# A change to a kernel

A Trainium2 kernel in raw Bass. Each change is traced through the code before it is run; then its result is given, and at the end why.

## The inputs

From the reference program:

~~~python
kernel_name = 'mk_sandwich_d1_jaxref_r4_9dda8c'
~~~

The reference program's inputs, by name, type and shape:

~~~text
L0_attn_x: float32 [1, 4096, 256]
L0_attn_ln1_g: float32 [256]
L0_attn_ln1_b: float32 [256]
L0_attn_ln2_g: float32 [256]
L0_attn_ln2_b: float32 [256]
L0_attn_att_mix_k: float32 [1, 1, 256]
L0_attn_att_mix_v: float32 [1, 1, 256]
L0_attn_att_mix_r: float32 [1, 1, 256]
L0_attn_time_decay: float32 [256]
L0_attn_time_first: float32 [256]
L0_attn_Wk: float32 [256, 256]
L0_attn_Wv: float32 [256, 256]
L0_attn_Wr: float32 [256, 256]
L0_attn_Wo: float32 [256, 256]
L0_attn_ffn_mix_k: float32 [1, 1, 256]
L0_attn_ffn_mix_r: float32 [1, 1, 256]
L0_attn_Wk_ffn: float32 [1024, 256]
L0_attn_Wr_ffn: float32 [256, 256]
L0_attn_Wv_ffn: float32 [256, 1024]
L0_ffn_w1s: float32 [256, 1024]
L0_ffn_w2s: float32 [256, 1024]
L0_ffn_w3s: float32 [1024, 256]
L0_ffn_W1: float32 [8, 256, 1024]
L0_ffn_W2: float32 [8, 256, 1024]
L0_ffn_W3: float32 [8, 1024, 256]
L0_ffn_Wg: float32 [256, 8]
~~~

## The kernel

This version passes the check below. Parts that the changes do not touch are left out, as marked.

~~~python
from contextlib import ExitStack
import concourse.bass as bass
from concourse import mybir
F32 = mybir.dt.float32
F16 = mybir.dt.float16
I32 = mybir.dt.int32
U32 = mybir.dt.uint32
ALU = mybir.AluOpType
ACT = mybir.ActivationFunctionType
AX = mybir.AxisListType
P = 128
T = 4096
C = 256
CT = C // P
F = 1024
FT = F // P
E = 8
CH = 256
TT = CH // P
NC = T // CH
NS = (T + E * (P - 1)) // P
REGION = T + CH + P
PART = C + 4
ROW = 3 * PART
SHARED, X1, ID, OFF, XF = 0, PART, 2 * PART, 2 * PART + 1, 2 * PART + 4
# ... lines 26 to 29 left out
PIECE = CT * F
# ... lines 31 to 33 left out
def wait(eng, sem, value):
    if not isinstance(value, int) or value > 0:
        eng.wait_ge(sem, value)
def build(nc, a):
    ctx = ExitStack()
    with ctx:
        def sb(name, shape, dt=F32):
            return ctx.enter_context(nc.sbuf_tensor(name, [P] + list(shape), dt))
        def ps(name, shape):
            return ctx.enter_context(nc.psum_tensor(name, [P] + list(shape), F32))
        sems = {}
        def S(name):
            if name not in sems:
                sems[name] = ctx.enter_context(nc.semaphore(name))
            return sems[name]
        w_split = nc.dram_tensor("w_split", (E, P, 3, 2, PIECE), F16).ap()
        routed_rows = nc.dram_tensor("routed_rows", (E * REGION, ROW), F32).ap()
        small = {n: sb("w_" + n, [2, CT, C], F16) for n in ("k", "v", "r", "fr")}
        w_o = sb("w_o", [CT, C])
        w_fk = sb("w_fk", [2, CT, F], F16)
        w_fv = sb("w_fv", [FT, C])
        w_gate = sb("w_gate", [2, CT, E], F16)
        arena = sb("arena", [16 * PIECE], F16)
        raw = [arena[:, b * 2 * PIECE:(b + 1) * 2 * PIECE].bitcast(F32) for b in range(3)]
        cut = [arena[:, b * 2 * PIECE:(b + 1) * 2 * PIECE].rearrange("p (h n) -> p h n", h=2) for b in (3, 4)]
        shared_w = arena[:, 10 * PIECE:].rearrange("p (m h n) -> p m h n", m=3, h=2)
        expert_w = [arena[:, b * 6 * PIECE:(b + 1) * 6 * PIECE].rearrange("p (m h n) -> p m h n", m=3, h=2)
                    for b in range(2)]
        ident = sb("ident", [P])
        G1, B1, G2, B2, MK, MV, MR, FK, FR, TIME_DECAY, TIME_FIRST, DECAY, MINUS_FIRST, MINUS_DECAY, COLUMNS = range(15)
        vec = sb("vec", [COLUMNS, CT])
        neg_decay = sb("neg_decay", [CT, CH])
        neg_half = sb("neg_half", [TT])
        eps = sb("eps", [TT])
        eps_ws = sb("eps_ws", [TT])
        ws = sb("ws", [TT])
        zero = sb("zero", [TT])
        iota_e = sb("iota_e", [E])
        iota_s = sb("iota_s", [NS, E])
        region_row = sb("region_row", [TT, E])
        below = sb("below", [P], F16)
        ones = sb("ones", [P], F16)
        tok = [TT, C]
        chan = [CT, CH]
        x_in = sb("x_in", tok)
        x_res = sb("x_res", tok)
        normed = [sb(f"normed{b}", tok) for b in range(2)]
        spread = [sb(f"spread{b}", [TT]) for b in range(2)]
        normed2 = sb("normed2", tok)
        xnT = [sb(f"xnT{b}", [CT, CH + 1]) for b in range(2)]
        xn2T = [sb(f"xn2T{b}", [CT, CH + 1]) for b in range(2)]
        delta = sb("delta", chan)
        delta2 = sb("delta2", chan)
        mixed = [sb(f"mixed{m}", chan) for m in range(3)]
        mix_s = [sb(f"mix_s{m}", [2] + chan, F16) for m in range(3)]
        mix2_s = [sb(f"mix2_s{m}", [2] + chan, F16) for m in range(2)]
        val = sb("val", chan)
        er = sb("er", chan)
        state = sb("state", [3, CT, CH + 1])
        top, aa, bb = (state[:, n] for n in range(3))
        dist = sb("dist", chan)
        den, now = mixed[0:2]
        ex = sb("ex", [4, CT, CH])
# ... lines 97 to 103 stand in the diff
        sh_s = sb("sh_s", [2, FT, CH], F16)
        rows = [sb(f"rows{b}", [TT, ROW]) for b in range(2)]
        xf_s = sb("xf_s", [2] + chan, F16)
        gu = [sb(f"gu{b}", [2, CH]) for b in range(GUS)]
        stats = [sb(f"stats{n}", [TT, 6]) for n in range(4)]
        mv = [sb(f"mv{n}", [TT, 2]) for n in range(4)]
        inv = [sb(f"inv{n}", [8, TT]) for n in range(4)]
        logit = sb("logit", [TT, E])
        best = sb("best", [TT, 8])
        best_at = sb("best_at", [TT, 8], U32)
        best_f = sb("best_f", [TT])
        onehot = sb("onehot", [TT, E], F16)
        next_row = sb("next_row", [TT, E])
        place = sb("place", [TT, E])
        row_f = sb("row_f", [TT])
        row_of = [sb(f"row_of{b}", [TT], U32) for b in range(2)]
        part_of = sb("part_of", [3, TT], U32)
        part_f = sb("part_f", [3, TT])
        hold_dve = sb("hold_dve", [1])
        hold_pool = sb("hold_pool", [1])
        warm = sb("warm", [1])
        expert_row = sb("expert_row", [4, E])
        expert_int = sb("expert_int", [2, E], I32)
        end_at = sb("end_at", [E], I32)
        ones_row = sb("ones_row", [E])
        slot_f = sb("slot_f", [3, NS])
        behind, skipped = (b.rearrange("p k n -> p (k n)")[:, 0:NS * E].rearrange("p (s e) -> p s e", e=E)
                           for b in (er, val))
        slot_expert = sb("slot_expert", [NS], I32)
        slot_row = sb("slot_row", [NS], I32)
        slot_x = [normed[0][:, 0, :], normed2[:, 0, :]]
        slot_rest = [rows[b][:, 1, 0:OFF + 1] for b in range(2)]
        slot_xs = [mix_s[b][:, :, :, 0:P] for b in range(2)]
        slot_g = [ex[:, b].rearrange("p k n -> p (k n)") for b in range(2)]
        slot_h = [kf_s[:, :, :, b * P:(b + 1) * P] for b in range(2)]
        slot_sum = [normed[1][:, b, :] for b in range(2)]
        slot_out = [normed[0][:, 1, :], normed2[:, 1, :]]
        slot_id = [row_of[b][:, 0:1] for b in range(2)]
        tp = [ps(f"tp{b}", [CT, CH]) for b in range(2)]
        up = [ps(f"up{b}", [2, CH]) for b in range(4)]
        yp = [ps(f"yp{b}", tok) for b in range(2)]
        x_tok = a["x"].rearrange("o (c t p) d -> (o c) p t d", c=NC, p=P)
        out_rows = a["out"].rearrange("o t d -> (o t) d")
        def tiles(w):
            return w.rearrange("(k p) n -> p k n", p=P)
        def flat(w):
            return w[:, :, :, :].rearrange("p h k n -> p h (k n)")
        pieces = [(tiles(a[n]), CT, C, flat(small[w]))
                  for n, w in (("kT", "k"), ("vT", "v"), ("rT", "r"), ("frT", "fr"))]
        pieces.append((tiles(a["gate"]), CT, E, flat(w_gate)))
        pieces.append((tiles(a["fkT"]), CT, F, flat(w_fk)))
        for m, n in enumerate(("w1s", "w2s", "w3s")):
            pieces.append((tiles(a[n]), (CT, CT, FT)[m], (F, F, C)[m], shared_w[:, m]))
        N_OWN = len(pieces)
        NEEDS_KVR, NEEDS_FFN, NEEDS_SHARED = 3, 6, 8
        OWN_HI = {(-2, 0): (0, 3), (-1, 2): (3, 4), (0, 0): (4, 6), (0, 2): (6, 7), (1, 2): (7, 9)}
        OWN_LO = {(-2, 0): (0, 3), (-1, 1): (3, 4), (1, 3): (4, 6), (1, 4): (6, 7), (2, 3): (7, 8), (2, 0): (8, 9)}
        OWN_LOADS = {(-1, 0): (4, 6), (0, 0): (6, 7), (0, 1): (8, 9), (1, 1): (7, 8)}
        OWN_BUFFER = [0, 1, 2, 4, 0, 1, 3, 1, 4]
        own_raw = raw + [c.rearrange("p h n -> p (h n)").bitcast(F32) for c in cut]
        def own_pieces(when, i, part=0):
            return range(*when.get((i, part), (0, 0))) if isinstance(i, int) else ()
        def early_piece(i, p, h):
            return [(h - 1, 0 if p == 0 else 2)] if not isinstance(i, int) or 0 <= h - 1 < E else []
        def late_piece(i, p, h):
            return [(h - 1, 1)] if p == 0 and (not isinstance(i, int) or 0 <= h - 1 < E) else []
        def last_late(i, p, h):
            return late_piece(i - 1, 1 - p, h + p - 1) if not at_step(i, NC + 1) else []
        def late_now(i, p, h):
            return late_piece(i, p, h) if at_step(i, NC) else []
        def own_in_raw(b, until=N_OWN):
            return OWN_BUFFER[:until].count(b)
        def on(c):
            return not isinstance(c, int) or 0 <= c < NC
        def at_step(i, n):
            return isinstance(i, int) and i == n
        def chunk_steps(eng, step):
            turns = (NC - 6) // 2 - 1
            for i in range(-1, 6):
                step(i, i % 2, i // 2)
            with eng.Fori(0, turns) as turn:
                step(2 * turn + 6, 0, turn + 3)
                step(2 * turn + 7, 1, turn + 3)
            for i in range(6 + 2 * turns, NC + 2):
                step(i, i % 2, i // 2)
        def slot_steps(eng, step, first=-1):
            turns = (NS - 7) // 2
            for j in range(first, 4):
                step(j, j % 2, j // 2)
            with eng.Fori(0, turns) as turn:
                step(2 * turn + 4, 0, turn + 2)
                step(2 * turn + 5, 1, turn + 2)
            for j in range(4 + 2 * turns, NS + 2):
                step(j, j % 2, j // 2)
        def is_slot(j):
            return not isinstance(j, int) or 0 <= j < NS
        block = ctx.enter_context(nc.Block())
        E_KEEP, E_DECAY, E_NOW, E_OLD = range(4)
        @block.sync
        def _(sp):
            def load_own(n):
                src, k, width, _ = pieces[n]
                b = OWN_BUFFER[n]
                if b in OWN_BUFFER[:n]:
                    sp.wait_ge(S("piece_lo"), max(o for o in range(n) if OWN_BUFFER[o] == b) + 1)
                sp.dma_start(own_raw[b][:, 0:k * width].rearrange("p (k n) -> p k n", k=k),
                             src).then_inc(S(f"piece_in{b}"), 16)
            def load_expert(e, m):
                src = tiles(a[("W1", "W2", "W3")[m]][bass.ds(e, 1)].rearrange("e k n -> (e k) n"))
                if isinstance(e, int) and e == 0:
                    sp.wait_ge(S("piece_lo"), max(n for n in range(N_OWN) if OWN_BUFFER[n] == m) + 1)
                wait(sp, S(f"expert_lo{m}"), e)
                sp.dma_start(raw[m].rearrange("p (k n) -> p k n", k=(CT, CT, FT)[m]),
                             src).then_inc(S(f"piece_in{m}"), 16)
            def store_expert(e, m):
                wait(sp, S(f"expert_lo{m}"), e + 1)
                sp.dma_start(w_split[bass.ds(e, 1), :, m], cut[m % 2]).then_inc(S(f"expert_out{m}"), 16)
            sp.dma_start(x_in[:], x_tok[0]).then_inc(S("x_in"), 16)
            for n in range(3):
                load_own(n)
            sp.dma_start(w_o[:], tiles(a["oT"])).then_inc(S("o_in"), 16)
            load_own(3)
            sp.dma_start(w_fv[:], tiles(a["fvT"])).then_inc(S("fv_in"), 16)
# ... lines 227 to 235 stand in the diff
                return half(w_split[bass.ds(e, 1), :, 0:2].rearrange("e p m h n -> (e p) m h n"), part)
            def likely_slots():
                sp.wait_ge(S("scattered1"), 16 * TT * (NC // 2 - 1))
                for m in range(3):
                    sp.wait_ge(S(f"expert_lo{m}"), E)
                    sp.wait_ge(S(f"expert_out{m}"), 16 * (E - 1))
                for part in range(2):
# ... lines 243 to 253 stand in the diff
                sp.wait_ge(S("zeroed"), 16 * E)
                for b in range(2):
                    sp.wait_ge(S(f"scattered{b}"), 16 * TT * (NC // 2 - b))
                for n in range(2):
# ... lines 258 to 267 stand in the diff
                        load_own(n)
                if on(i - 1):
                    wait(sp, S("x1"), TT * (i - 1))
                    sp.dma_start(x_res[:], x_tok[bass.ds(i - 1, 1)]).then_inc(S("x_res"), 16)
                if on(i + 2):
                    wait(sp, S("normed"), TT * (i + 2))
                    sp.dma_start(x_in[:], x_tok[bass.ds(i + 2, 1)]).then_inc(S("x_in"), 16)
                for e, m in early_piece(i + 1, 1 - p, h + p) + late_piece(i + 1, 1 - p, h + p):
                    load_expert(e, m)
                for e, m in early_piece(i, p, h) + last_late(i, p, h) + late_now(i, p, h):
                    store_expert(e, m)
                if at_step(i, NC + 1):
                    likely_slots()
                    zeros_at_ends()
                    first_slots()
            chunk_steps(sp, step)
        def three(pe, out, stat, mov, first, last):
            pe.matmul(out, stat(0), mov(0), start=first, stop=False)
            pe.matmul(out, stat(0), mov(1), start=False, stop=False)
            return pe.matmul(out, stat(1), mov(0), start=False, stop=last)
        @block.tensor
        def _(pe):
            def transposes(bank, src, done):
                for t in range(TT):
                    for k in range(CT):
                        m = pe.transpose(bank[:, k, t * P:(t + 1) * P], src[:, t, k * P:(k + 1) * P], ident[:])
                m.then_inc(S(done), 1)
            def channel_major(bank, weights, x, done):
                for j in range(2):
                    for k in range(CT):
                        m = three(pe, bank[:, j, :], lambda s: weights(j, s, k), lambda s: x[:, s, k, :],
                                  k == 0, k == CT - 1)
                m.then_inc(S(done), 1)
            def token_major(bank, x, w, tiles, done, ready=None):
                for t in range(TT):
                    for k in range(tiles):
                        if ready and t == 0 and k % 2 == 0:
                            ready(k // 2)
                        m = three(pe, bank[:, t, :], lambda s: x[:, s, k, t * P:(t + 1) * P],
                                  lambda s: w(s, k), k == 0, k == tiles - 1)
                m.then_inc(S(done), 1)
            def slot_step(j, b, h):
                if is_slot(j + 1):
                    wait(pe, S(f"slot_x_in{1 - b}"), 16 * (h + b + 1))
                    wait(pe, S("slot_x_lo"), j)
                    for k in range(CT):
                        m = pe.transpose(tp[1 - b][:, k, 0:P], slot_x[1 - b][:, k * P:(k + 1) * P], ident[:])
                    m.then_inc(S("slot_t"), 1)
# ... lines 316 to 322 stand in the diff
                                f = q * FT // 2 + g
                                for k in range(CT):
                                    mm = three(pe, up[2 * q + m][:].rearrange("p k n -> p (k n)")[:, g * P:(g + 1) * P],
                                               lambda s: expert_w[b][:, m, s, k * F + f * P:k * F + (f + 1) * P],
                                               lambda s: slot_xs[b][:, s, k, :], k == 0, k == CT - 1)
                        mm.then_inc(S("slot_up"), 1)
                if is_slot(j - 1):
                    wait(pe, S(f"slot_w2_{1 - b}"), 16 * (h + 2 * b))
                    wait(pe, S("slot_h_lo"), 2 * j)
                    wait(pe, S("slot_sum"), j - 2)
                    if at_step(j, 2):
                        pe.wait_ge(S("y_sh"), NC)
                    for f in range(FT):
                        mm = three(pe, yp[1 - b][:, 0, :], lambda s: slot_h[1 - b][:, s, f, :],
                                   lambda s: expert_w[1 - b][:, 2, s, f * C:(f + 1) * C], f == 0, f == FT - 1)
                    mm.then_inc(S("slot_dn"), 1)
            pe.wait_ge(S("ident"), 2)
            def step(i, p, h):
                c0, c1, c2, c3 = i, i - 1, i - 2, i - 3
                def projection(m):
                    if not on(c0):
                        return
                    name = ("k", "v", "r")[m]
                    w = small[name]
                    if at_step(i, 0) and m == 0:
                        pe.wait_ge(S("piece_lo"), NEEDS_KVR)
                    wait(pe, S("mix_lo"), 3 * c0 + m + 1)
                    if on(c2 - 1):
                        wait(pe, S(("gu", "gelu", "gu")[m]), PAIRS * c2 - (1, 0, 0)[m])
                    elif on(c1 - 1):
                        wait(pe, S("relu"), 4 * c1 - 2 + m)
                    elif on(c0 - 1):
                        wait(pe, S(("dist", "val", "er")[m]), c0)
                    channel_major(up[m], lambda j, s, k: w[:, s, k, j * P:(j + 1) * P], mix_s[m], name + "_mm")
                def transpose_normed2():
                    if on(c1):
                        wait(pe, S("normed2"), TT * (c1 + 1))
                        wait(pe, S("xnT"), CT * (c0 + 1) if on(c0) else CT * NC)
                        transposes(tp[1], normed2, "t2_mm")
                def transpose_xf(c, b):
                    if on(c):
                        wait(pe, S("xf"), TT * (c + 1))
                        wait(pe, S("placed"), c)
                        transposes(tp[0], rows[b][:, :, XF:XF + C], "t4_mm")
                def transpose_next():
                    if on(i + 1):
                        wait(pe, S("normed"), TT * (i + 2))
                        wait(pe, S("xn2T"), CT * c0)
                        transposes(tp[1], normed[1 - p], "t0_mm")
                def gate():
                    if not on(c2):
                        return
                    if at_step(i, 2):
                        pe.wait_ge(S("piece_lo"), NEEDS_SHARED)
                    wait(pe, S("xf_lo"), c2 + 1)
                    for t in range(TT):
                        for k in range(CT):
                            m = three(pe, tp[0][:, 0, t * E:(t + 1) * E],
                                      lambda s: xf_s[:, s, k, t * P:(t + 1) * P],
                                      lambda s: w_gate[:, s, k, :], k == 0, k == CT - 1)
                    m.then_inc(S("gate_mm"), 1)
                def ranks(c):
# ... lines 385 to 457 left out
                def channel_mix_down(q):
# ... lines 459 to 467 left out
                    if q == 3:
                        for f in range(FT):
                            m = pe.matmul(yp[1][:, 1, :], kf[:, f, P:CH], w_fv[:, f, :], start=(f == 0),
# ... lines 471 to 552 left out
        def _(act):
            act.dma_start(vec[:, 0:DECAY, :], a["columns"]).then_inc(S("vec_in"), 16)
            def own_hi(n):
                _, k, width, dst = pieces[n]
# ... lines 557 to 571 left out
            def channel_norm(dst, bank, g, b, c, mm, done, mixes, n_mix, halo):
# ... lines 573 to 575 left out
                for k in range(CT):
                    act.activation(dst[:, k, 1:CH + 1], bank[:, k, :], ACT.Identity, bias=vec[:, b, k:k + 1],
# ... lines 578 to 599 left out
            def step(i, p, h):
# ... lines 601 to 613 left out
                def above(pair):
                    if on(c0):
                        wait(act, S("dist"), c0 + 1)
                        wait(act, S("num"), c0)
                        for n, v, sign in ABOVE[2 * pair:2 * pair + 2]:
                            for k in range(CT):
                                act.activation(ex[:, n, k, :], dist[:, k, :], ACT.Relu, bias=vec[:, v, k:k + 1],
                                               scale=sign / WS).then_inc(S("above"), 1)
                def exps(pair):
                    if on(c0):
                        n = 2 * pair
                        wait(act, S("above"), 8 * c0 + 2 * n + 4)
                        act.activation(ex[:, n:n + 2], ex[:, n:n + 2], ACT.Exp, scale=-1.0).then_inc(S("exps"), 1)
                def xn2T_norm():
                    if on(c1):
                        channel_norm(xn2T[1 - p], tp[1], G2, B2, c1, "t2_mm", "xn2T", "mix2", 2, "halo2")
                def xnT_norm():
                    if on(i + 1):
                        channel_norm(xnT[1 - p], tp[1], G1, B1, i + 1, "t0_mm", "xnT", "mix", 3, "halo")
                def xf_hi(c):
                    if on(c):
                        wait(act, S("t4_mm"), c + 1)
                        wait(act, S("sh_up_mm"), PAIRS * c)
                        act.activation(xf_s[:, 0], tp[0][:], ACT.Copy).then_inc(S("xf_hi"), 1)
                def mix2_hi(m):
                    if on(c1):
                        wait(act, S("fk_mm"), 4 * c1)
                        wait(act, S("r2_mm"), c1)
                        wait(act, S("mix2"), CT * (2 * c1 + 2 - m))
                        act.activation(mix2_s[m][:, 0], mixed2[m][:], ACT.Copy).then_inc(S("mix2_hi"), 1)
                def relu_up(q):
                    if on(c1):
                        n = 4 * c1 + q
                        wait(act, S("fk_mm"), n + 1)
                        wait(act, S("kf"), n - 1)
                        act.activation(relu_k[q % 2][:], up[(11 + q) % 4][:], ACT.Relu,
                                       scale=1 / WS).then_inc(S("relu"), 1)
                def square(q):
                    if on(c1):
                        n = 4 * c1 + q
                        wait(act, S("relu"), n + 1)
                        wait(act, S("fv_mm"), c1)
                        act.activation(kf[:, 2 * q:2 * q + 2, :], relu_k[q % 2][:], ACT.Square).then_inc(S("kf"), 1)
                def sigmoid():
                    if on(c1):
                        wait(act, S("r2_mm"), c1 + 1)
                        wait(act, S("x1"), TT * c1)
                        act.activation(gate_r[:], yp[0][:], ACT.Tanh, scale=0.5 / WS).then_inc(S("sig"), 1)
                def gelu(g):
                    if on(c2):
                        wait(act, S("sh_gate_mm"), PAIRS * c2 + g + 1)
                        wait(act, S("sh_lo"), PAIRS * c2 + g + 1 - GUS)
                        act.activation(gu[g % GUS][:], up[(3 + 2 * g) % 4][:], ACT.Gelu,
                                       scale=1 / WS).then_inc(S("gelu"), 1)
                def sh_hi(g):
                    if on(c2):
                        wait(act, S("gu"), PAIRS * c2 + g + 1)
                        wait(act, S("sh_dn_mm"), c2)
                        act.activation(sh_s[:, 0, 2 * g:2 * g + 2, :], gu[g % GUS][:],
                                       ACT.Copy).then_inc(S("sh_hi"), 1)
                def mix_hi(m):
                    if on(i + 1):
                        wait(act, S("mix"), CT * (3 * (i + 1) + m + 1))
                        wait(act, S(("k", "v", "r")[m] + "_mm"), i + 1)
                        act.activation(mix_s[m][:, 0], mixed[m][:], ACT.Copy).then_inc(S("mix_hi"), 1)
                def ln2():
                    if on(c0):
                        wait(act, S("inv1"), c0 + 1)
                        wait(act, S("t2_mm"), c0)
                        normalized(normed2, x2, 1, 1, 7, "normed2")
                def xf(c, b):
                    if on(c):
                        wait(act, S("inv3"), c + 1)
                        normalized(rows[b][:, :, XF:XF + C], rows[b][:, :, X1:X1 + C], 3, 1, 7, "xf")
# ... lines 688 to 699 stand in the diff
                def early_hi():
                    for e, m in early_piece(i + 1, 1 - p, h + p):
                        expert_hi(e, m)
                def exp_table():
                    if on(c0):
                        act.activation(warm[:], eps[:, 0:1], ACT.Exp)
                def y_shared(c, b, sent):
                    if on(c):
                        wait(act, S("sh_dn_mm"), c + 1)
                        wait(act, S(f"scattered{b}"), 16 * TT * sent)
                        act.activation(rows[b][:, :, SHARED:SHARED + C], yp[1][:], ACT.Copy,
                                       scale=1 / (WS * HS)).then_inc(S("y_sh"), 1)
                last = at_step(i, NC) or at_step(i, NC + 1)
                own(0)
                if at_step(i, 2):
                    xf(c2, p)
                xn2T_norm()
                if at_step(i, 2):
                    xf_hi(c2)
                value()
                if not (at_step(i, NC + 1) or at_step(i, 2)):
                    xf(c2, p)
                above(0)
                if not (at_step(i, NC + 1) or at_step(i, 2)):
                    xf_hi(c2)
                if not at_step(i, 1):
                    above(1)
                mix2_hi(1)
                mix2_hi(0)
                if at_step(i, 1):
                    above(1)
                exps(0)
                receptance()
                exps(1)
                own(1)
# ... lines 735 to 742 stand in the diff
                relu_up(0)
                if not at_step(i, NC + 1):
                    y_shared(c3, 1 - p, h + p - 2)
                square(0)
                relu_up(1)
                xnT_norm()
                square(1)
                relu_up(2)
                relu_up(3)
                square(2)
                square(3)
                sigmoid()
                if at_step(i, NC):
# ... lines 756 to 763 stand in the diff
                sh_hi(1)
                if at_step(i, NC + 1):
                    gelu(3)
                if not at_step(i, NC):
                    late_hi()
                    early_hi()
                mix_hi(2)
                own(2)
                if not at_step(i, NC + 1):
                    gelu(2)
                if last:
                    sh_hi(2)
                if not at_step(i, NC + 1):
                    gelu(3)
                exp_table()
                if not last:
                    sh_hi(2)
                ln2()
                sh_hi(3)
                if at_step(i, NC):
                    xf(c1, 1 - p)
                    xf_hi(c1)
                if at_step(i, NC + 1):
                    slot_step(-1, 1, -1)
                if last:
                    y_shared(c2, p, h - 1)
            def expert_of(n):
                return act.value_load(slot_expert[0:1, bass.ds(n, 1)], min_val=0, max_val=E - 1)
            def rows_of(n):
                return bass.ds(act.value_load(slot_row[0:1, bass.ds(n, 1)], min_val=0, max_val=E * REGION - P), P)
            def load_weights(n, b, part, used, value):
                e = expert_of(n)
                fresh = None
                if not isinstance(n, int) or n >= 2:
                    fresh = e != expert_of(n - 2)
                if at_step(n, 0):
                    act.wait_ge(S("slot_w2_0"), 16)
                    fresh = e != 0
                wait(act, S(used), value)
                if part == 2:
                    dst, src = expert_w[b][:, 2], w_split[bass.ds(e, 1), :, 2]
                else:
                    def half(w):
                        return w.rearrange("p m h (k n) -> p (m h k) n", k=CT)[:, :, part * F // 2:(part + 1) * F // 2]
                    dst = half(expert_w[b][:, 0:2])
                    src = half(w_split[bass.ds(e, 1), :, 0:2].rearrange("e p m h n -> (e p) m h n"))
                act.dma_start(dst, src, cond=fresh).then_inc(S(f"slot_w{part}_{b}"), 16)
            def load_x(n, b):
                act.dma_start(slot_x[b], routed_rows[rows_of(n), XF:XF + C]).then_inc(S(f"slot_x_in{b}"), 16)
            def slot_step(j, b, h):
                if is_slot(j + 1):
                    wait(act, S("slot_t"), j + 2)
                    act.activation(slot_xs[1 - b][:, 0], tp[1 - b][:, :, 0:P], ACT.Copy).then_inc(S("slot_x_hi"), 1)
                if is_slot(j + 3):
                    load_x(j + 3, 1 - b)
                if is_slot(j):
                    load_weights(j, b, 2, "slot_dn", j - 1)
                    for q in range(2):
                        wait(act, S("slot_up"), 2 * j + q + 1)
                        wait(act, S("slot_h_lo"), 2 * j + q - 1)
                        act.activation(slot_g[q], up[2 * q][:].rearrange("p k n -> p (k n)"), ACT.Gelu,
                                       scale=1 / WS).then_inc(S("slot_gelu"), 1)
                        if is_slot(j + 2):
                            load_weights(j + 2, b, q, "slot_up", 2 * j + q + 1)
                        wait(act, S("slot_g"), 2 * j + q + 1)
                        wait(act, S("slot_dn"), j - 1)
                        act.activation(slot_h[b][:, 0, q * FT // 2:(q + 1) * FT // 2, :],
                                       slot_g[q].rearrange("p (f n) -> p f n", n=P),
                                       ACT.Copy).then_inc(S("slot_h_hi"), 1)
                    if at_step(j, 0):
                        act.wait_ge(S("scattered_rest"), 16 * TT * 2)
                    at = rows_of(j)
                    wait(act, S("slot_done"), j - 1)
                    act.dma_start(slot_rest[b], routed_rows[at, 0:OFF + 1]).then_inc(S(f"slot_rest_in{b}"), 16)
            chunk_steps(act, step)
            slot_steps(act, slot_step, 0)
        @block.vector
        def _(dve):
            def held(sem, value):
                wait(dve, sem, value)
                if not isinstance(value, int):
                    dve.memset(hold_dve[:], 0.0)
            dve.memset(neg_half[:], -0.5).then_inc(S("const"), 1)
            dve.memset(eps[:], EPS).then_inc(S("const"), 1)
            dve.memset(eps_ws[:], EPS * WS * WS).then_inc(S("const"), 1)
            dve.memset(ws[:], WS).then_inc(S("const"), 1)
            dve.memset(zero[:], 0.0).then_inc(S("const"), 1)
            def own_lo(n):
                _, k, width, dst = pieces[n]
                dve.wait_ge(S("piece_hi"), n + 1)
                dve.scalar_tensor_tensor(out=dst[:, 1, :], in0=own_raw[OWN_BUFFER[n]][:, 0:k * width],
                                         scalar=WS, in1=dst[:, 0, :], op0=ALU.mult,
                                         op1=ALU.subtract).then_inc(S("piece_lo"), 1)
            def expert_lo(e, m):
                wait(dve, S("expert_hi"), 3 * e + m + 1)
                dve.scalar_tensor_tensor(out=cut[m % 2][:, 1, :], in0=raw[m], scalar=WS, in1=cut[m % 2][:, 0, :],
                                         op0=ALU.mult, op1=ALU.subtract).then_inc(S(f"expert_lo{m}"), 1)
            def moments(n, src, c):
                for t in range(TT):
                    dve.bn_stats(stats[n][:, t, :], src[:, t, :]).then_inc(S(f"stats{n}"), 1)
                held(S(f"stats{n}"), TT * (c + 1))
                for t in range(TT):
                    dve.bn_aggr(mv[n][:, t, :], stats[n][:, t, :]).then_inc(S(f"mv{n}"), 1)
            def ln0_moments(c):
                wait(dve, S("x_in"), 16 * (c + 1))
                moments(0, x_in, c)
            def halo(buf, c, b, done, norm):
                wait(dve, S(norm), CT * (c + 1))
                last = 0 if isinstance(c, int) and c == 0 else CH
                dve.tensor_copy(buf[b][:, :, 0:1], buf[1 - b][:, :, last:last + 1]).then_inc(S(done), 1)
            def mix0(c, b, m):
                x = xnT[b]
                if m == 0:
                    wait(dve, S("denominator"), 4 * c - 1)
                if m == 1:
                    wait(dve, S("num"), c)
                wait(dve, S("delta"), c + 1)
                for k in range(CT):
                    dve.scalar_tensor_tensor(out=mixed[m][:, k, :], in0=delta[:, k, :],
                                             scalar=vec[:, MK + m, k:k + 1], in1=x[:, k, 0:CH],
                                             op0=ALU.mult, op1=ALU.add).then_inc(S("mix"), 1)
            def mix2(c, b):
                x = xn2T[b]
                wait(dve, S("delta2"), c + 1)
                wait(dve, S("kf"), 4 * c)
                for m in (1, 0):
                    for k in range(CT):
                        dve.scalar_tensor_tensor(out=mixed2[m][:, k, :], in0=delta2[:, k, :],
                                                 scalar=vec[:, FK + m, k:k + 1], in1=x[:, k, 0:CH],
                                                 op0=ALU.mult, op1=ALU.add).then_inc(S("mix2"), 1)
            def mix2_lo(c, m):
                wait(dve, S("mix2_hi"), 2 * c + 2 - m)
                dve.tensor_tensor(mix2_s[m][:, 1], mixed2[m][:], mix2_s[m][:, 0],
                                  ALU.subtract).then_inc(S("mix2_lo"), 1)
            def carry(c):
                dve.tensor_copy(state[:, :, :, 0:1], state[:, :, :, CH:CH + 1]).then_inc(S("carry"), 1)
            def tops(c):
                wait(dve, S("k_mm"), c + 1)
                wait(dve, S("carry"), c + 1)
                for k in range(CT):
                    dve.tensor_tensor_scan(out=top[:, k, 1:CH + 1], data0=neg_decay[:, k, :], data1=up[0][:, k, :],
                                           initial=top[:, k, 0:1], op0=ALU.add, op1=ALU.max).then_inc(S("top"), 1)
            def distances(c):
                wait(dve, S("top"), CT * (c + 1))
                dve.tensor_tensor(dist[:], up[0][:], top[:, :, 0:CH], ALU.subtract).then_inc(S("dist"), 1)
            def kept(c):
# ... lines 910 to 912 left out
                dve.tensor_tensor(dist[:], ex[:, E_KEEP], val[:], ALU.mult).then_inc(S("kept"), 1)
            def scan_b(c):
                wait(dve, S("exps"), 2 * c + 1)
                for k in range(CT):
                    dve.tensor_tensor_scan(out=bb[:, k, 1:CH + 1], data0=ex[:, E_DECAY, k, :],
                                           data1=ex[:, E_KEEP, k, :], initial=bb[:, k, 0:1], op0=ALU.mult,
                                           op1=ALU.add).then_inc(S("bb"), 1)
            def scan_a(c):
                wait(dve, S("kept"), c + 1)
                for k in range(CT):
                    dve.tensor_tensor_scan(out=aa[:, k, 1:CH + 1], data0=ex[:, E_DECAY, k, :],
                                           data1=dist[:, k, :], initial=aa[:, k, 0:1], op0=ALU.mult,
                                           op1=ALU.add).then_inc(S("aa"), 1)
            def den_old(c):
                wait(dve, S("bb"), CT * (c + 1))
                wait(dve, S("exps"), 2 * (c + 1))
                dve.tensor_tensor(den[:], ex[:, E_OLD], bb[:, :, 0:CH], ALU.mult).then_inc(S("denominator"), 1)
            def den_now(c):
                wait(dve, S("denominator"), 4 * c + 1)
                dve.tensor_tensor(den[:], den[:], ex[:, E_NOW], ALU.add).then_inc(S("denominator"), 1)
# ... lines 933 to 940 left out
            def num_old(c):
                wait(dve, S("aa"), CT * (c + 1))
                wait(dve, S("exps"), 2 * (c + 1))
                dve.tensor_tensor(dist[:], ex[:, E_OLD], aa[:, :, 0:CH], ALU.mult).then_inc(S("old"), 1)
# ... lines 945 to 985 left out
            def next_ids(c, b):
                if not isinstance(c, int) or c >= 2:
                    dve.tensor_scalar(rows[b][:, :, ID:ID + 1], rows[b][:, :, ID:ID + 1], float(2 * CH), None,
# ... lines 989 to 1036 left out
            def step(i, p, h):
# ... lines 1038 to 1049 left out
                def own(part):
                    for n in own_pieces(OWN_LO, i, part):
# ... lines 1052 to 1058 left out
                def parts():
                    if at_step(i, NC + 1):
                        for part in range(3):
                            dve.tensor_scalar(part_f[:, part, :], row_f[:], 3.0, float(part), ALU.mult,
# ... lines 1063 to 1085 left out
                if at_step(i, NC + 1):
# ... lines 1087 to 1089 left out
                    dve.tensor_copy(end_at[:], next_row[:, 0, :]).then_inc(S("end_at"), 1)
# ... lines 1091 to 1163 left out
                if at_step(i, NC):
                    dve.wait_ge(S("num"), NC)
                    dve.wait_ge(S("denominator"), 4 * NC)
                    dve.memset(zero_row, 0.0).then_inc(S("zero_row"), 1)
# ... lines 1168 to 1195 left out
            def places_of_slots():
                then(dve.tensor_scalar(expert_row[:, GAP, 0:E - 1], expert_row[:, SLOTS, 0:E - 1], float(-P),
                                       float(REGION), ALU.mult, ALU.add))
# ... lines 1199 to 1225 left out
            def slot_step(j, b, h):
                if is_slot(j - 2):
# ... lines 1228 to 1237 left out
                    dve.tensor_scalar(slot_id[b], slot_rest[b][:, ID - SHARED:ID - SHARED + 1], float(NO_TOKEN), None,
# ... lines 1239 to 1262 left out
        def _(pool):
# ... lines 1264 to 1311 left out
            def difference(out, x, c, halo_done, mixes, n_mix, norm, done):
# ... lines 1313 to 1315 left out
                pool.tensor_tensor(out[:], x[:, :, 1:CH + 1], x[:, :, 0:CH], ALU.subtract).then_inc(S(done), 1)
# ... lines 1317 to 1320 left out
            pool.iota(region_row[:], [[0, TT], [REGION, E]], base=0, channel_multiplier=0,
# ... lines 1322 to 1326 left out
            for b in range(2):
                pool.iota(rows[b][:, :, ID:ID + 1], [[P, TT], [0, 1]], base=b * CH - NO_TOKEN, channel_multiplier=1,
# ... lines 1329 to 1335 left out
            def step(i, p, h):
# ... lines 1337 to 1346 left out
                def now_of():
                    if on(c0):
                        wait(pool, S("exps"), 2 * c0 + 2)
                        wait(pool, S("val"), c0 + 1)
                        pool.tensor_tensor(now[:], ex[:, E_NOW], val[:], ALU.mult).then_inc(S("now"), 1)
# ... lines 1352 to 1373 left out
                def scatter_part(part, done):
                    for t in range(TT):
                        pool.indirect_dma_start(
                            out=routed_rows.rearrange("r (n d) -> (r n) d", n=3),
                            out_offset=bass.IndirectOffsetOnAxis(ap=part_of[:, part, t:t + 1], axis=0),
                            in_=rows[p][:, t, part * PART:(part + 1) * PART], in_offset=None).then_inc(S(done), 16)
                def scatter(c, b):
                    if on(c) and not at_step(i, NC + 1):
# ... lines 1382 to 1385 left out
                        for t in range(TT):
                            pool.indirect_dma_start(
                                out=routed_rows, out_offset=bass.IndirectOffsetOnAxis(ap=row_of[b][:, t:t + 1], axis=0),
# ... lines 1389 to 1427 left out
            def slot_step(j, b, h):
                if is_slot(j - 2):
# ... lines 1430 to 1438 left out
                    pool.indirect_dma_start(
                        out=out_rows, out_offset=bass.IndirectOffsetOnAxis(ap=slot_id[b], axis=0),
# ... lines 1441 to 1475 left out
~~~

## The check

Each version is built for the chip and then run in the instruction-level simulator with its race detector on. The run must end, and the outputs must be finite and agree with the reference within bounds. A version can fail by a data race, a semaphore race, a deadlock, NaN or inf, wrong values, a read of memory that it has not written, or a refusal by the build. The simulator fills memory that was never written with NaN and refuses most reads of bytes that still belong to an earlier tile. The race detector takes semaphore waits and drains, with what follows from them, as order. Queue order serves between TensorE's matmuls and transposes, except in the row-tile case below; on another engine it does not order a compute instruction's write after an earlier compute instruction's read, whatever the distance. It also counts as data races, when nothing orders them, two engines on one PSUM bank and 32-partition quadrant, reads included; two matmuls from different row tiles of one tiling mode into one bank and quadrant; and two Pool instructions in which different Q7 cores both read or both write the same 16 partitions, the cores being counted from each operand's start partition. A wait on an engine's compute instruction covers its earlier compute instructions. Most reads of SBUF or PSUM bytes last written under another tensor's name are refused, padding included.

## Change 1, to the kernel above

~~~diff
--- before.py
+++ after.py
@@ -97,7 +97,7 @@
         x2 = sb("x2", tok)
         gate_r = sb("gate_r", tok)
         relu_k = [sb(f"relu_k{b}", chan) for b in range(2)]
-        zero_row = ex.rearrange("p n k c -> p (n k c)")[:, 2 * CT * CH:2 * CT * CH + ROW]
+        zero_row = ex.rearrange("p n k c -> p (n k c)")[:, 2 * CT * CH:2 * CT * CH + ROW - ID]
         mixed2 = relu_k
         kf_s = sb("kf_s", [2, FT, CH], F16)
         kf = kf_s.rearrange("p h f n -> p (h f n)").bitcast(F32).rearrange("p (f n) -> p f n", f=FT)
@@ -227,9 +227,9 @@
             def zeros_at_ends():
                 sp.wait_ge(S("end_at"), 1)
                 sp.wait_ge(S("zero_row"), 1)
-                for e in range(E // 2):
+                for e in range(E):
                     at = sp.value_load(end_at[0:1, e:e + 1], min_val=0, max_val=E * REGION - P)
-                    sp.dma_start(routed_rows[bass.ds(at, P)], zero_row).then_inc(S("zeroed"), 16)
+                    sp.dma_start(routed_rows[bass.ds(at, P), ID:ROW], zero_row).then_inc(S("zeroed"), 16)
             def half(w, part):
                 return w.rearrange("p m h (k n) -> p (m h k) n", k=CT)[:, :, part * F // 2:(part + 1) * F // 2]
             def up_halves(e, part):
@@ -243,11 +243,6 @@
                     sp.dma_start(half(expert_w[0][:, 0:2], part),
                                  half(w_split[0, :, 0:2], part)).then_inc(S(f"slot_w{part}_0"), 16)
                 sp.dma_start(expert_w[0][:, 2], w_split[0, :, 2]).then_inc(S("slot_w2_0"), 16)
-                for m in range(3):
-                    sp.wait_ge(S(f"expert_out{m}"), 16 * E)
-                for part in range(2):
-                    sp.dma_start(half(expert_w[1][:, 0:2], part),
-                                 half(w_split[0, :, 0:2], part)).then_inc(S(f"slot_w{part}_1"), 16)
             def first_slots():
                 sp.wait_ge(S("slot_table"), 2)
                 sp.wait_ge(S("scattered_xf"), 16 * TT)
@@ -258,10 +253,17 @@
                     at = sp.value_load(slot_row[0:1, n:n + 1], min_val=0, max_val=E * REGION - P)
                     sp.dma_start(slot_x[n], routed_rows[bass.ds(at, P), XF:XF + C]).then_inc(S(f"slot_x_in{n}"), 16)
                     e = sp.value_load(slot_expert[0:1, n:n + 1], min_val=0, max_val=E - 1)
+                    if n == 1:
+                        for m in range(3):
+                            sp.wait_ge(S(f"expert_out{m}"), 16 * E)
                     for part in range(2):
-                        sp.wait_ge(S(f"slot_w{part}_{n}"), 16)
-                        sp.dma_start(half(expert_w[n][:, 0:2], part), up_halves(e, part),
-                                     cond=e != 0).then_inc(S(f"slot_w{part}_{n}"), 16)
+                        if n == 0:
+                            sp.wait_ge(S(f"slot_w{part}_0"), 16)
+                            sp.dma_start(half(expert_w[0][:, 0:2], part), up_halves(e, part),
+                                         cond=e != 0).then_inc(S(f"slot_w{part}_0"), 16)
+                        else:
+                            sp.dma_start(half(expert_w[1][:, 0:2], part),
+                                         up_halves(e, part)).then_inc(S(f"slot_w{part}_1"), 16)
             def step(i, p, h):
                 for part in range(2):
                     for n in own_pieces(OWN_LOADS, i, part):
@@ -316,7 +318,7 @@
                 if is_slot(j):
                     wait(pe, S("slot_x_lo"), j + 1)
                     for q in range(2):
-                        wait(pe, S(f"slot_w{q}_{b}"), 16 * (h + 2))
+                        wait(pe, S(f"slot_w{q}_{b}"), 16 * (h + 2 - b))
                         wait(pe, S("slot_g"), 2 * j + q - 1)
                         for m in range(2):
                             for g in range(FT // 2):
@@ -688,12 +690,6 @@
                 def own(part):
                     for n in own_pieces(OWN_HI, i, part):
                         own_hi(n)
-                def zeros_at_end(e):
-                    if at_step(i, NC + 1):
-                        act.wait_ge(S("end_at"), 1)
-                        act.wait_ge(S("zero_row"), 1)
-                        at = act.value_load(end_at[0:1, e:e + 1], min_val=0, max_val=E * REGION - P)
-                        act.dma_start(routed_rows[bass.ds(at, P)], zero_row).then_inc(S("zeroed"), 16)
                 def late_hi():
                     for e, m in late_piece(i, p, h):
                         expert_hi(e, m)
@@ -735,8 +731,6 @@
                 gelu(0)
                 if at_step(i, NC):
                     late_hi()
-                zeros_at_end(E // 2)
-                zeros_at_end(E // 2 + 1)
                 gelu(1)
                 if not at_step(i, -1):
                     ln0(i + 1, 1 - p)
@@ -756,8 +750,6 @@
                     early_hi()
                 mix_hi(0)
                 sh_hi(0)
-                zeros_at_end(E // 2 + 2)
-                zeros_at_end(E // 2 + 3)
                 if at_step(i, NC + 1):
                     gelu(2)
                 mix_hi(1)
~~~

### Trace

1. The diff, hunk by hunk.
   - `zero_row` shrinks from ROW = 780 to ROW - ID = 260 columns of `ex`.
   - `zeros_at_ends` loops over E = 8 on SP and writes only columns ID:ROW of `routed_rows`; semaphore `zeroed`.
   - `likely_slots` loses three waits on `expert_out{m}` at 16 * E and the two guessed loads into `expert_w[1]`.
   - `first_slots` gains those waits at n == 1 and loads `expert_w[1]` unconditionally, once per part.
   - The PE wait on `slot_w{q}_{b}` becomes 16 * (h + 2 - b).
   - ACT loses `zeros_at_end` and its four calls.

2. Constants. C = 256, PART = 260, ROW = 780. SHARED = 0, X1 = 260, ID = 520, OFF = 521, XF = 524. ID:ROW is columns 520 to 779, so it covers ID, OFF, two spare columns and XF. The source is 260 wide on 128 partitions and the destination is 128 rows of 260: the shapes agree.

3. Does another tile overwrite `zero_row` before SP reads it? Each `ex[:, n]` holds CT * CH = 512 elements, so the slice is 1024 to 1283, inside `ex[:, 2]`. `slot_g` uses `ex[:, 0]` and `ex[:, 1]`. The memset stands under `at_step(i, NC)` after the waits on `num` and `denominator`, and SP waits `zero_row` at 1. The exponentials at step NC + 1 are off because c0 = 17. No overwrite is printed.

4. Count of `zeroed`. Before, SP issued four DMAs and ACT four. Now SP issues eight, so the total is 128, and `sp.wait_ge(S("zeroed"), 16 * E)` asks for 128. The removed ACT block carried waits on `end_at` and `zero_row`; both are still held by SP, the only remaining issuer. The semaphore count closes.

5. Count of `slot_w0_1`. SP adds 16 once. PE at j = 1 has b = 1, h = 0 and waits 16. ACT at j = 1 runs `load_weights(3, 1, q, ...)`, bringing 32; PE at j = 3 has h = 1 and waits 32. At j = 37, h = 18, the wait is 304: one load by SP and eighteen by ACT for slots 3 to 37. For b = 0, j = 0 waits 32, from the guessed load and the conditional one, as before. No hang follows from these.

6. Does the load of `expert_w[1][:, 0:2]` overwrite bytes still in use? `expert_w[1]` starts at 6 * PIECE, and its first two matrices end at 10 * PIECE, exactly `cut[0]` and `cut[1]`. The stores out of `cut` complete at `expert_out{m}` = 128, and each store waited for `expert_lo{m}`. The three waits precede the n == 1 loads. Shared weights begin at 10 * PIECE and are not touched here. Closed.

7. Slot 0 now comes before the waits at 16 * E. Can it read an expert still being stored? Its conditional load reads `w_split[e]` only for `e != 0`; up to seven experts are covered by the wait at 112. Only e = 7 would escape that wait, which needs the first seven experts empty. ACT's early loads for slots 0, 1 and 2 likewise name low experts on ordinary routing. For slot 3 ACT waits `slot_up` 3, which PE reaches only after `slot_w0_1`, hence after SP's waits. This is at most a data-dependent risk.

8. Deadlock through the moved waits? The last stores are issued before `likely_slots`: at step 16 `late_now` and `early_piece` give experts' last pieces (7, 1) and (7, 0), and at step 17 `early_piece` gives (7, 2). Waiting for all eight is therefore met.

9. Now the columns no longer zeroed. Which instruction reads them? ACT issues `act.dma_start(slot_rest[b], routed_rows[at, 0:OFF + 1])` for every slot, 128 rows, columns 0 to 521. That includes SHARED (0 to 259) and X1 (260 to 519). Real token rows get them from the scatters. Rows past an expert's last token, inside its last slot of 128, had them only from the zero DMA.

10. Are such rows present? NS = (4096 + 8 * 127) // 128 = 39 slots, while 4096 tokens fill only 32. For an expert with, say, 500 tokens, four slots cover 512 rows, and rows 500 to 511 are pad. Wherever a count is not a multiple of 128, a slot contains pad rows. `routed_rows` is a fresh `nc.dram_tensor` with no printed initialisation; the zero DMA wrote whole rows and now writes from ID onward. So columns 0 to 519 of pad rows have no writer in the printed lines.

11. Does the dropped output excuse this? `iota` starts IDs at base `b * CH - NO_TOKEN`, and `slot_id` adds NO_TOKEN back, so a zero ID becomes NO_TOKEN, which the output scatter presumably discards; its remaining arguments are left out. Rows are partitions, and VectorE lanes do not mix partitions (the Trainium skill on VectorE says each lane is an independent pipeline), so the garbage stays in its row and final values would likely be right. But the check itself fails a read of memory that was not written, and unwritten bytes are NaN. The DMA into `slot_rest` reads them, and the later output sum on DVE, in left-out lines, would carry NaN.

12. Order for `slot_rest` otherwise: ACT waits `slot_up` 1, behind PE's `slot_w0_0` 32, behind SP's wait on `zeroed`, and waits `scattered_rest`. So order is sound; the missing writes remain.

13. Weighing. Counts, buffer reuse and order close, with the e = 7 case at most a data-dependent risk. The read of SHARED and X1 in pad rows is met on every schedule wherever an expert's count is not a multiple of 128. The forecast is a refused read of never-written memory, with NaN on the way as the nearest alternative form of the same fault. A pass remains possible if the simulator tolerates a DMA over unwritten DRAM whose rows are discarded.

Verdict before the run: it reads memory that it has not written, or goes out of bounds (chance of passing: 24 in 100).

### Result

The version produced NaN or inf.

~~~text
NonfiniteError: routed_rows has 65520 nan elements, 98.0603448275862%
~~~

## Trying a fix

Steps 9 and 10 found it. 65520 NaN of 66816 is 126 * 520 of 128 * 522: `slot_rest` reads 126 pad rows with columns 0 to 519 unwritten. A repair must write every column read, so `zero_row` and its DMA regain full rows; SP remains sole issuer.

~~~diff
--- before.py
+++ after.py
@@ -98,5 +98,5 @@
         gate_r = sb("gate_r", tok)
         relu_k = [sb(f"relu_k{b}", chan) for b in range(2)]
-        zero_row = ex.rearrange("p n k c -> p (n k c)")[:, 2 * CT * CH:2 * CT * CH + ROW - ID]
+        zero_row = ex.rearrange("p n k c -> p (n k c)")[:, 2 * CT * CH:2 * CT * CH + ROW]
         mixed2 = relu_k
         kf_s = sb("kf_s", [2, FT, CH], F16)
@@ -230,5 +230,5 @@
                 for e in range(E):
                     at = sp.value_load(end_at[0:1, e:e + 1], min_val=0, max_val=E * REGION - P)
-                    sp.dma_start(routed_rows[bass.ds(at, P), ID:ROW], zero_row).then_inc(S("zeroed"), 16)
+                    sp.dma_start(routed_rows[bass.ds(at, P)], zero_row).then_inc(S("zeroed"), 16)
             def half(w, part):
                 return w.rearrange("p m h (k n) -> p (m h k) n", k=CT)[:, :, part * F // 2:(part + 1) * F // 2]
~~~

All 780 columns of each pad row are written before the wait on `zeroed` at 128, so the read of 522 columns meets zeros. The slice ends at column 1804 of 2048 and takes no new space; `slot_g` stays below 1024. The count is unchanged. What remains is the part of the change that the failure may have hidden: the waits on `expert_out` placed after slot 0, and the new count on `slot_w{q}_1`. Both traced clean for low experts in the first slots. Chance of passing: 88 in 100.

The patched version passed the check.

The run confirms that the full-row zero fill closes the fault, and that SP alone can issue all eight DMAs with the moved waits; the patched version was not run on a chip. It cures the fault but gives up the narrowed fill: the first slots again wait for all 780 columns. In the printed lines only the `slot_rest` load needs columns 0 to 519, so zeroing them separately ahead of that load was another place.

## Why change 1 failed

The deciding rule is the check's: DRAM that nothing has written holds NaN, and a load of it is an error even where the row's result is to be discarded. Waits cannot help, because the order is sound and the bytes are missing. Before the change, whole-row DMAs from SP and ACT, counted by `zeroed`, protected the load.

On a chip the pad rows would hold old bytes. Whether the output scatter discards them lies in left-out arguments, so harm is unclear (not run).

The trace in hindsight. The forecast was right in the fault, but the verdict named a read of unwritten memory where the run reported NaN. Steps 9 and 10 decided it and hold.

Step 13 is false in "a refused read of never-written memory": the run reported `NonfiniteError` on `routed_rows`, the form that step named second. Its doubt whether a DMA over unwritten DRAM is tolerated is settled: it is not.

Step 11 rested on left-out lines for the discarded output and the DVE sum; the message names `routed_rows`, not that sum. The patch leaves the waits of step 7 alone; the e = 7 case was not shown to have run.

To carry over. When a zero fill of padding rows is narrowed to fewer columns, list every later load of those rows by its column range, and check that each column it reads still has a writer, even where the row's result is meant to be discarded.
